# A change to a kernel

A Trainium2 kernel in raw Bass. Each change is traced through the code before it is run; then its result is given, and at the end why.

## The inputs

From the reference program:

~~~python
kernel_name = 'mk_xattn_seq_d2_seqx_r4_7123b8'
~~~

The reference program's inputs, by name, type and shape:

~~~text
x: float32 [8, 112, 512]
ctx_2048: float32 [8, 375, 512]
mask_Bx1xSxS2_ff0: float32 [8, 1, 112, 375]
L0_xattn_Wq: float32 [512, 512]
L0_xattn_bq: float32 [512]
L0_xattn_Wk: float32 [512, 128]
L0_xattn_bk: float32 [128]
L0_xattn_Wv: float32 [512, 128]
L0_xattn_bv: float32 [128]
L0_xattn_Wo: float32 [512, 512]
L0_xattn_bo: float32 [512]
L0_xattn_gamma: float32 [512]
L0_xattn_beta: float32 [512]
L1_xattn_ln1_scale: float32 [512]
L1_xattn_ln1_offset: float32 [512]
L1_xattn_wq1: float32 [512, 2048]
L1_xattn_bq1: float32 [2048]
L1_xattn_wk1: float32 [512, 2048]
L1_xattn_bk1: float32 [2048]
L1_xattn_wv1: float32 [512, 2048]
L1_xattn_bv1: float32 [2048]
L1_xattn_wo1: float32 [2048, 512]
L1_xattn_bo1: float32 [512]
L1_xattn_bias_k1: float32 [1, 1, 16, 128]
L1_xattn_bias_v1: float32 [1, 1, 16, 128]
L1_xattn_ln2_scale: float32 [512]
L1_xattn_ln2_offset: float32 [512]
L1_xattn_wq2: float32 [512, 2048]
L1_xattn_bq2: float32 [2048]
L1_xattn_wk2: float32 [512, 2048]
L1_xattn_bk2: float32 [2048]
L1_xattn_wv2: float32 [512, 2048]
L1_xattn_bv2: float32 [2048]
L1_xattn_wo2: float32 [2048, 512]
L1_xattn_bo2: float32 [512]
L1_xattn_bias_k2: float32 [1, 1, 16, 128]
L1_xattn_bias_v2: float32 [1, 1, 16, 128]
L1_xattn_ln_mlp_scale: float32 [512]
L1_xattn_ln_mlp_offset: float32 [512]
L1_xattn_w_fc1: float32 [512, 2048]
L1_xattn_b_fc1: float32 [2048]
L1_xattn_w_fc2: float32 [2048, 512]
L1_xattn_b_fc2: float32 [512]
~~~

## The kernel

This version passes the check below. Parts that the changes do not touch are left out, as marked.

~~~python
from contextlib import ExitStack
import concourse.bass as bass
from concourse import mybir
F32 = mybir.dt.float32
F32R = mybir.dt.float32r
ALU = mybir.AluOpType
ACT = mybir.ActivationFunctionType
AX_X = mybir.AxisListType.X
P = 128
B, L, S, D = 8, 112, 375, 512
HALVES = 2
HB = B // HALVES
T = HB * L
DC = D // P
SC = 3
KC = S // SC
SK = S + 1
NH0, HD0 = 32, 16
C0 = 4
HPC = NH0 // C0
KV2 = 2
ATT = 2
NH1, HD1 = 16, 128
G1 = 4
HPG = NH1 // G1
GW = HPG * HD1
NG = ATT * G1
MLPG = 4
# ... lines 29 to 32 left out
PJ, SCR, TP = 3, 2, 2
def places(names):
    return {n: i for i, n in enumerate(names)}
def padded(n):
    return -(-n // PJ) * PJ
def pre_units(half):
    names = [("n", 0, s) for s in range(SC) if half == 0] + [("vt", 0)]
    for b in range(HB):
        if b + 1 < HB:
            names += [("n", b + 1, s) for s in range(SC) if half == 0] + [("vt", b + 1)]
        names.append(("v", b))
    return names
def pre_mids(half):
    names = [("n", 0, s) for s in range(SC) if half == 0] + [("vt", 0)]
    for b in range(HB):
        names += [("n", b + 1, s) for s in range(SC) if half == 0 and b + 1 < HB] + [("v", b)]
        names += [("vt", b + 1)] if b + 1 < HB else []
    return names
def group_units():
    names = [("q", h) for h in range(HPG)]
    for b in range(HB):
        names += [("k", b, 0), ("k", b, 1), ("k", b, 2)]
        if b == HB - 1:
            names += [("v", 0, h) for h in range(HPG)]
# ... lines 57 to 63 stand in the diff
GU = places(group_units())
GM = places([n for n in group_units() if n[0] != "o"])
# ... lines 66 to 71 stand in the diff
pj_at, mid_at = 0, 0
for half in range(HALVES):
    at, mid = {"pre": pj_at}, {"pre": mid_at}
    at["prime"] = at["pre"] + padded(len(PRE[half]))
    mid["prime"] = mid["pre"] + len(PRE[half])
    at["chunk"], mid["chunk"] = at["prime"] + 12, mid["prime"] + 2 + HPC // 2
    at["w0"], mid["w0"] = at["chunk"] + C0 * PJ_CU, mid["chunk"] + C0 * MID_CU
    pj_at, mid_at = at["w0"] + padded(HB), mid["w0"]
    for a in range(ATT):
        at["ln", a], mid["ln", a] = pj_at, mid_at
        at["g", a], mid["g", a] = pj_at + padded(HB), mid_at + HB
        pj_at, mid_at = at["g", a] + G1 * PJ_GU, mid["g", a] + G1 * MID_GU
    at["ln", ATT], mid["ln", ATT] = pj_at, mid_at
    at["mlp"], mid["mlp"] = pj_at + padded(HB), mid_at + HB
    pj_at = at["mlp"] + MLPG * padded(MLP_U[half])
    mid_at = mid["mlp"] + MLPG * (HPG + (SC if half == 0 else 0))
    at["end"] = pj_at
    PJ_AT.append(at)
# ... lines 90 to 94 left out
SC_A = C0 * SC_CU + 4
SC_H = SC_A + NG * SC_GU
TP_CU = HB * HPC + 2 * HB + HB
TP_A = C0 * TP_CU
TP_H = TP_A + NG * SC_GU
TM_CU = TP_CU - 2 * HB
TM_A = C0 * TM_CU
TM_H = TM_A + NG * SC_GU
O_CU = 2 * HB
O_H = C0 * O_CU
C1 = C0 + 1
B_Q0, B_G, B_M = 1, 1 + C1, 1 + C1 + 2 * NG
WB_H = B_M + MLPG
FREE_B = WB_H - 1
WK_H = C1 + NG
WO_H = 1 + NG + MLPG
RAW_X = 2
RAW_C = RAW_X + DC
RAW_W0 = RAW_C + 2 * C1
RAW_A = RAW_W0 + DC
RAW_GU = 4 * DC
RAW_M = RAW_A + NG * RAW_GU
RAW_H = RAW_M + MLPG * 2 * DC
assert RAW_H % 2 == 0
PRM_LN = NG * 16
PRM_B1 = PRM_LN + 3 * 8
PRM_C = PRM_B1 + 16
PRM_N = PRM_C + 2 + C0 * 3
CUR_A = 1 + 2 * C0
CUR_H = CUR_A + NG + MLPG
CHAIN_H, STD_H = 2 * HB + 5 * (ATT + 1), HB + ATT + 1
ST_H = (2 + NG) * HB
# ... lines 127 to 132 stand in the diff
for n in range(HB * HPC):
    TP_ORDER.append(("probs", n))
    if n >= 9 and n % 4 == 1:
# ... lines 136 to 145 left out
def xattn_program(nc, x, x_t, ctx_t, mask, wq0, wk0, wv0, wo0, wq, wk, wv, wo, w1, w2,
                  bias_v, bv, prm_in, rows_in, out):
    bx_dram = nc.dram_tensor("bx_scratch", (NG, 3, HPG * GW), F32, kind="Internal").ap()
    ctx_dram = nc.dram_tensor("ctx_copy", (D, HB, S), F32, kind="Internal").ap()
    nat_dram = nc.dram_tensor("nat_scratch", (B, KC, NAT), F32, kind="Internal").ap()
    with ExitStack() as ctx:
# ... lines 152 to 157 left out
        nat = sb("nat", [P, NAT], F32R)
# ... lines 159 to 171 left out
        bx = sb("bx", [P, GW], F32R)
        ex = sb("ex", [P, L2], F32R)
# ... lines 174 to 191 left out
        qo_hi, qo_lo = qo[:, 0:HPG, :], qo[:, HPG:2 * HPG, :]
# ... lines 193 to 206 left out
        stage = [[rr[:, 0:NAT], qo[:].rearrange("p h t -> p (h t)")[:, 0:NAT]], [rr[:, 0:NAT], rr[:, NAT:2 * NAT]]]
        pj = [ctx.enter_context(nc.psum_tensor(f"pj{i}", [P, 512], F32)) for i in range(PJ)]
# ... lines 209 to 211 left out
        pj_ready, pj_mid, pj_free = sem("pj_ready"), sem("pj_mid"), sem("pj_free")
# ... lines 213 to 226 left out
        nat_out = [sem("nat_out0"), sem("nat_out1")]
        nat_in, ex_in, bx_in = sem("nat_in"), sem("ex_in"), sem("bx_in")
        cur_ready, sel_zero, sel_ready = sem("cur_ready"), sem("sel_zero"), sem("sel_ready")
        v0c_ready, kbias_hi = sem("v0c_ready"), sem("kbias_hi")
# ... lines 231 to 240 left out
        pool_passed, dve_passed, pe_passed, sp_passed, act_passed = (
            sem("pool_passed"), sem("dve_passed"), sem("pe_passed"), sem("sp_passed"), sem("act_passed"))
        first_ctx = [t[:, 0:DC * S].rearrange("p (c n) -> p c n", c=DC) for t in (xacc, probs_flat)]
        came = [[first_ctx[b % 2] for b in range(HB)], [ctx_lo[:, :, b, 0:S].bitcast(F32) for b in range(HB)]]
        rows8 = probs_flat[0:NG, 0:3 * GW].rearrange("p (r n) -> p r n", r=3)
        block = ctx.enter_context(nc.Block())
        @block.sync
        def _(sp):
            sp.dma_start(prm, prm_in).then_inc(setup_dma, 16)
            sp.dma_start(rows8[:, 0, :], bias_v).then_inc(setup_dma, 16)
            sp.dma_start(rows8[:, 1, :], bv).then_inc(setup_dma, 16)
            def load(n, src, shape):
                slot = n % 2
                dst = raw[:, slot, 0:shape[0] * shape[1]]
                if shape[0] > 1:
                    dst = dst.rearrange("p (c n) -> p c n", c=shape[0])
                sp.wait_ge(raw_free[slot], n // 2 + 1)
                sp.dma_start(dst, src).then_inc(raw_ready[slot], 16)
            def load_rows(n, w, rows, cols):
                for c in range(DC):
                    load(n + c, w[rows + c * P:rows + (c + 1) * P, cols:cols + GW], (1, GW))
            for hf in range(HALVES):
# ... lines 263 to 296 stand in the diff
                    gtp = hf * TP_H + TP_A + ag * SC_GU
                    def store_extra(b):
                        sp.wait_ge(tp_free, gtp + b * HPG + HPG + TP)
                        cols = slice(b % 2 * L, b % 2 * L + L)
                        for r, part in enumerate((pt_hi, pt_hi, pt_lo)):
                            sp.dma_start(ex[r * HPG:(r + 1) * HPG, cols].bitcast(F32),
                                         part[KC:KC + 1, :, (SC - 1) * L:SC * L].bitcast(F32)).then_inc(ex_in, 16)
                    if ag == 0:
                        sp.wait_ge(bx_out, 48)
                    else:
                        sp.wait_ge(pj_ready, (at["g", (ag - 1) // G1] + (ag - 1) % G1 * PJ_GU) + GU["v", 1, HPG - 1] + 1)
                    sp.sem_inc(sp_passed, 1)
# ... lines 309 to 331 stand in the diff
                    sp.sem_inc(sp_passed, 1)
                    for b in range(HB):
                        sp.dma_start(came[1][b], ctx_dram[:, b, :].rearrange("(c p) n -> p c n", p=P)).then_inc(ctx_in[b], 16)
                for m in range(MLPG):
# ... lines 336 to 345 stand in the diff
        @block.gpsimd
        def _(pool):
            nc.gpsimd.memset(ident[:], 0.0).then_inc(setup_pool, 1)
            nc.gpsimd.memset(eps[:, 0:1], EPS0)
# ... lines 350 to 355 stand in the diff
            nc.gpsimd.affine_select(out=ident[:], in_=ident[:], compare_op=ALU.not_equal, fill=1.0,
                                    base=0, pattern=[[-1, P]], channel_multiplier=1).then_inc(setup_pool, 1)
            for s in raw_free:
                pool.sem_inc(s, 1)
            def split_free(n, shape, hi, lo, signal, k, done):
# ... lines 361 to 365 left out
                pool.sem_inc(pool_passed, 1)
# ... lines 367 to 370 left out
                pool.sem_inc(raw_free[slot], 1)
# ... lines 372 to 382 left out
            for hf in range(HALVES):
# ... lines 384 to 386 left out
                pool.wait_ge(pj_free, PJ_AT[hf]["pre"] + PJ)
                for c in range(DC):
                    split_free(base + RAW_X + c, (1, T), h_hi[:, c, :], h_lo[:, c, :], tok_ready, 1, hf * DC + c + 1)
                for c in range(C1):
                    columns0(base + RAW_C + 2 * c, "b", [f[:, 0:D] for f in flat["b"]], 1, free_b + c, use_b + B_Q0 + c)
                    columns0(base + RAW_C + 2 * c + 1, "k", flat["k"], 1, hf * WK_H + c, hf * WK_H + c)
                weights(base + RAW_W0, "o", hf * WO_H, hf * WO_H)
                def queries1(ag):
                    weights(base + RAW_A + ag * RAW_GU + DC, "b", free_b + C1 + 2 * ag, use_b + B_G + 2 * ag)
                def keys1(ag):
                    weights(base + RAW_A + ag * RAW_GU, "k", hf * WK_H + C1 + ag, hf * WK_H + C1 + ag)
                keys1(0)
                queries1(0)
                for ag in range(NG):
                    gb = base + RAW_A + ag * RAW_GU
                    weights(gb + 2 * DC, "o", hf * WO_H + 1 + ag, hf * WO_H + 1 + ag)
                    weights(gb + 3 * DC, "b", free_b + C1 + 2 * ag + 1, use_b + B_G + 2 * ag + 1)
                    if ag + 1 < NG:
                        keys1(ag + 1)
                        queries1(ag + 1)
                for m in range(MLPG):
                    mb = base + RAW_M + m * 2 * DC
                    weights(mb, "b", free_b + C1 + 2 * NG + m, use_b + B_M + m)
                    weights(mb + DC, "o", hf * WO_H + 1 + NG + m, hf * WO_H + 1 + NG + m)
        @block.tensor
        def _(pe):
            def three(dst, lhs, rhs, first, last):
# ... lines 414 to 419 left out
            def natural(half, b, base, k=1):
                pe.wait_ge(ctx_in[b], half * 16 + 16)
                for s in range(SC):
                    pe.wait_ge(pj_free, base + s + 1)
                    for c in range(DC):
                        last = transpose(pj[(base + s) % PJ][0:KC, c * P:(c + 1) * P],
                                         came[half][b][:, c, s * KC:(s + 1) * KC], P)
                    last.then_inc(pj_ready, k if s == SC - 1 else 1)
            def q_stage(base, use):
                for h in range(HPG):
# ... lines 430 to 436 left out
                    last.then_inc(pj_ready, 1)
            def out_part(base, use, unit, b, src, ready=None, pad=1):
                pe.wait_ge(pj_free, base + unit + 1)
                for h in range(HPG):
                    if b == 0:
                        pe.wait_ge(w_ready["o"], use * DC + h + 1)
                    if ready is not None:
                        ready(h)
                    last = three(pj[unit % PJ][0:L, :],
                                 [s[:, h, b * L:(b + 1) * L] for s in src],
                                 (w_hi["o"][:, h, :], w_lo["o"][:, h, :]), h == 0, h == HPG - 1)
                last.then_inc(pj_ready, pad)
            def ln_stage(base, nl):
                for b in range(HB):
# ... lines 451 to 454 left out
                    last.then_inc(pj_ready, 3 if b == HB - 1 else 1)
            pe.wait_ge(setup_dve, 1)
            for hf in range(HALVES):
                at, pre = PJ_AT[hf], PRE[hf]
                pjb = at["pre"]
                def values_t(b):
# ... lines 461 to 468 left out
                    last.then_inc(pj_ready, 1)
                def values(b):
# ... lines 471 to 473 left out
                    pe.sem_inc(pe_passed, 1)
# ... lines 475 to 477 left out
                    last.then_inc(pj_ready, 1 if b < HB - 1 else 1 + padded(len(pre)) - len(pre))
# ... lines 479 to 488 left out
                pe.sem_inc(pe_passed, 1)
                def queries0(base, unit, use, chunks):
# ... lines 491 to 496 left out
                    if chunks[-1] == DC - 1:
                        last.then_inc(pj_ready, 1)
                def keys0(base, unit, use, b, chunks):
# ... lines 500 to 505 left out
                    if chunks[-1] == DC - 1:
                        last.then_inc(pj_ready, 1)
                def place(base, q, unit, j):
# ... lines 509 to 514 left out
                    last.then_inc(pj_ready, 3 if j == HPC - 1 else 1)
# ... lines 516 to 530 left out
                with pe.Fori(0, C0) as c8:
# ... lines 532 to 543 left out
                    def weigh0(u, s):
                        if u == 0:
                            pe.wait_ge(v0c_ready, (hf * C0 + c8) * 2 + 2)
# ... lines 547 to 555 left out
                    def four_transpose0(u):
# ... lines 557 to 559 left out
                        pe.sem_inc(pe_passed, 1)
# ... lines 561 to 564 left out
                    def out_transpose0(b):
                        unit = tp_unit("batch", b)
                        pe.wait_ge(o_nat_ready, (hf * C0 + c8) * HB + b + 1)
# ... lines 568 to 601 left out
                for b in range(HB):
                    out_part(at["w0"], hf * WO_H, b, b, ot0, pad=3 if b == HB - 1 else 1)
                def attend(a, g):
                    ag = hf * NG + a * G1 + g
                    gpj = at["g", a] + g * PJ_GU
# ... lines 607 to 609 left out
                    use_k, use_o = hf * WK_H + C1 + a * G1 + g, hf * WO_H + 1 + a * G1 + g
                    def keys1(b, h):
                        unit = GU["k", b, h]
                        pe.wait_ge(pj_free, gpj + unit + 1)
# ... lines 614 to 619 left out
                        last.then_inc(pj_ready, 1)
                    def scores1(b, h):
                        n = b * HPG + h
                        pe.wait_ge(pj_free, gpj + GU["k", b, h] + 1 + PJ)
                        pe.wait_ge(exp_ready, gsc + n + 1)
                        three(scores[n % SCR][0:L, 0:SK],
                              [q[:, h, b * L:(b + 1) * L] for q in (qo_hi, qo_lo)],
                              (k_hi[:, h, :], k_lo[:, h, :]), True, True).then_inc(sc_ready, 1)
                    def transpose1(b, h):
                        n = b * HPG + h
                        pe.wait_ge(norm_ready, ag * SC_GU + n + 1)
                        pe.wait_ge(tp_free, gtp + n + 1)
                        for s in range(SC):
                            last = transpose(tp[n % TP][0:KC + 1, s * L:(s + 1) * L],
                                             probs[0:L, h, s * KC:(s + 1) * KC + 1], L)
                        last.then_inc(tp_ready, 1)
# ... lines 636 to 642 stand in the diff
                            last = three(pj[unit % PJ][:, 0:T],
                                         [n[0:KC, s, c * P:(c + 1) * P] for n in nat_parts],
                                         [p[0:KC, :, s * L:(s + 1) * L] for p in pt_parts], s == 0, s == SC - 1)
                        last.then_inc(pj_ready, 1)
                    def values1(pair, h):
                        unit = GU["v", pair, h]
                        pe.wait_ge(pj_free, gpj + unit + 1)
                        dst = pj[unit % PJ][:, 0:L2]
                        for c in range(DC):
                            if h == 0:
                                pe.wait_ge(pj_free, gpj + GU["r", 2 * pair + 1, c] + 1 + PJ)
                                if pair == 0:
                                    pe.wait_ge(w_ready["b"], (use_b + 1) * DC + c + 1)
                            three(dst, [w["b"][:, c, h * P:(h + 1) * P] for w in (w_hi, w_lo)],
                                  [r[:, c, h, :] for r in r_parts], c == 0, False)
                        if h == 0:
# ... lines 659 to 665 stand in the diff
                            if b % 2 == 0:
                                pe.wait_ge(pj_free, gpj + GU["v", b // 2, h] + 1 + PJ)
                        out_part(gpj, use_o, GU["o", b], b, (qo_hi, qo_lo), ready)
                    q_stage(gpj, use_b)
                    for b in range(HB):
# ... lines 671 to 688 left out
                            weigh1(b - 1, 0)
                        scores1(b, 2)
                        if b > 0:
# ... lines 692 to 704 stand in the diff
                    out1(3)
                for a in range(ATT):
                    ln_stage(at["ln", a], hf * NL + a)
                    pe.wait_ge(pj_free, at["g", a] + PJ)
                    pe.sem_inc(pe_passed, 1)
                    with pe.Fori(0, G1) as g:
                        attend(a, g)
                ln_stage(at["ln", ATT], hf * NL + ATT)
                pe.wait_ge(pj_free, at["mlp"] + PJ)
                pe.sem_inc(pe_passed, 1)
# ... lines 715 to 728 stand in the diff
                act.wait_ge(ready, n)
                if bias is None:
                    i = nc.scalar.activation(dst, src, ACT.Copy)
                else:
                    i = nc.scalar.activation(dst, src, ACT.Identity, bias=bias)
# ... lines 734 to 745 left out
                                             ACT.Copy).then_inc((ln_hi, pj_mid)[k], 1)
            def split_ctx(half, b):
                act.wait_ge(ctx_in[b], half * 16 + 16)
# ... lines 749 to 755 stand in the diff
            def load_ctx(b):
                act.dma_start(came[0][b], ctx_t[:, b, :].rearrange("(c p) n -> p c n", p=P)).then_inc(ctx_in[b], 16)
            load_ctx(0)
            for n in "bk":
                act.sem_inc(w_free[n], 1)
            act.wait_ge(setup_bv, 2 + 2 * HPG)
            load_ctx(1)
            for r, f in enumerate((flat["o"][0], flat["o"][1], flat["o"][0])):
                act.dma_start(bx_dram[:, r, :], f[0:NG, :].bitcast(F32)).then_inc(bx_out, 16)
            act.sem_inc(out_done, 16)
            for hf in range(HALVES):
                at, mid, pre = PJ_AT[hf], MID_AT[hf], PRE[hf]
                pjb = at["pre"]
                act.wait_ge(out_done, hf * 16 + 16)
                act.sem_inc(act_passed, 1)
                def values_t(b):
                    move(vt, pj[pre["vt", b] % PJ][:, 0:SK], pj_ready, pjb + pre["vt", b] + 1, mid=pj_mid)
                def values(b):
                    move(v0[0][0:KC, b * SC:(b + 1) * SC, :],
                         pj[pre["v", b] % PJ][0:KC, 0:SC * P].rearrange("p (s n) -> p s n", s=SC),
                         pj_ready, pjb + pre["v", b] + 1, mid=pj_mid)
                def nat0(b):
                    split_ctx(0, b)
                    natural(0, b, pjb + pre["n", b, 0])
# ... lines 780 to 785 left out
                for b in range(HB):
                    if b + 1 < HB and hf == 0:
                        nat0(b + 1)
                    if b + 1 < HB:
                        act.wait_ge(pj_ready, pjb + pre["v", b] + 1)
# ... lines 791 to 793 left out
                def queries0(base, unit):
                    act.wait_ge(pj_ready, base + unit + 1)
                    act.sem_inc(w_free["b"], 1)
                    nc.scalar.activation(q0_split[0], pj[unit % PJ][:, 0:T], ACT.Identity,
                                         bias=cur[:, 1:2]).then_inc(pj_mid, 1)
                def keys0(base, unit, b):
                    move(k0[b % 2], pj[unit % PJ][:, 0:SK], pj_ready, base + unit + 1,
                         bias=cur[:, 2:3], mid=pj_mid)
                def placed(base, unit, j):
                    move(qo[:, j, :], pj[unit % PJ][:, 0:T], pj_ready, base + unit + 1, mid=pj_mid)
# ... lines 804 to 808 left out
                                         accum_out=row_sum[0:L, b % 2, j:j + 1]).then_inc(exp_ready, 1)
                ppj = at["prime"]
                act.wait_ge(bx_out, 48)
# ... lines 812 to 818 stand in the diff
                keys0(ppj, PR_KEYS, 0)
                placed(ppj, PR_PLACED + 1, 1)
                placed(ppj, PR_PLACED + 3, 3)
# ... lines 822 to 826 left out
                with act.Fori(0, C0) as c8:
# ... lines 828 to 839 left out
                    for n in range(SC_CU):
# ... lines 841 to 843 left out
                        move(pt0[n // 4 % 2][0][0:KC, n % 4, :], tp[unit % TP][0:KC, 0:SC * L], tp_ready,
                             ctp + unit + 1, mid=tp_mid)
                        exps0(csc, n + 3)
                        if j == 1:
# ... lines 848 to 850 left out
                            if b == HB - 2:
                                act.sem_inc(w_free["k"], 1)
# ... lines 853 to 865 left out
                act.sem_inc(w_free["k"], 1)
                act.wait_ge(exp_ready, hf * SC_H + SC_A + SCR)
                act.dma_start(tmp[0][0:L, :], rows_in[0:1, 0:D].partition_broadcast(L)).then_inc(bo_in, 16)
                for b in range(HB):
                    act.dma_start(xa[0:L, b, :], x[(hf * HB + b) * L:(hf * HB + b + 1) * L, :]).then_inc(x_in[b], 16)
                act.dma_start(probs_flat[0:L, D:3 * D],
# ... lines 872 to 877 stand in the diff
                    gsc = hf * SC_H + SC_A + (a * G1 + g) * SC_GU
                    gtp = hf * TP_H + TP_A + (a * G1 + g) * SC_GU
                    def keys1(b, h):
                        unit = GU["k", b, h]
                        move(k_hi[:, h, 0:S], pj[unit % PJ][:, 0:S], pj_ready, gpj + unit + 1,
                             bias=cur[:, 4 + h:5 + h], mid=pj_mid)
                        if b == HB - 1 and h == HPG - 1:
                            act.sem_inc(w_free["k"], 1)
# ... lines 886 to 891 left out
                    def split_p(b, h):
                        n = b * HPG + h
                        if h == 0:
                            act.wait_ge(ex_in, 16 + (ag * HB + b) * 48)
                        move(pt_hi[0:KC + 1, h, :], tp[n % TP][0:KC + 1, 0:SC * L], tp_ready,
                             gtp + n + 1, mid=tp_mid)
                    def weigh1(b, c):
                        unit = GU["r", b, c]
# ... lines 900 to 905 stand in the diff
                             gpj + unit + 1, bias=cur[:, 12 + h:13 + h], mid=pj_mid)
                        if pair == 1 and h == HPG - 1:
                            act.sem_inc(w_free["b"], 1)
                    act.wait_ge(cur_ready, hf * CUR_H + CUR_A + a * G1 + g + 1)
                    for h in range(HPG):
                        if h == 2:
                            act.wait_ge(bias_added, hf * 16 + a * HB + 2 * HB)
                        if h == 3:
                            act.wait_ge(pj_free, gpj + 1 + PJ)
                        act.wait_ge(pj_ready, gpj + h + 1)
                        nc.scalar.activation(tmp[h % 3][:, 0:T], pj[h % PJ][:, 0:T], ACT.Identity,
                                             bias=cur[:, h:h + 1], scale=SCALE1).then_inc(pj_mid, 1)
                    act.sem_inc(w_free["b"], 1)
                    for b in range(HB):
# ... lines 920 to 923 left out
                        if b > 0:
                            split_p(b - 1, 0)
                            split_p(b - 1, 1)
# ... lines 927 to 931 left out
                        if b > 0:
                            split_p(b - 1, 2)
                            split_p(b - 1, 3)
# ... lines 935 to 944 left out
                    for h in range(HPG):
                        split_p(HB - 1, h)
# ... lines 947 to 950 left out
                for a in range(ATT):
# ... lines 952 to 954 left out
                    ln_std(hf * CHAIN_H + a * 5 + (2 * HB + 4), slice(0, HB), 1)
# ... lines 956 to 959 left out
                ln_std((hf + 1) * CHAIN_H - 1, slice(0, HB), 1)
                ln_stage(hf * NL + ATT)
                for m in range(MLPG):
                    mpj = at["mlp"] + m * padded(MLP_U[hf])
                    act.wait_ge(cur_ready, hf * CUR_H + CUR_A + NG + m + 1)
                    for h in range(HPG):
                        act.wait_ge(pj_free, mpj + h + 1)
                        if h == 2:
                            act.wait_ge(bias_added, hf * 16 + 16)
                        act.wait_ge(pj_ready, mpj + h + 1)
                        nc.scalar.activation(tmp[h % 3][:, 0:T], pj[(mpj + h) % PJ][:, 0:T], ACT.Gelu,
# ... lines 971 to 978 stand in the diff
        @block.vector
        def _(dve):
            def lo_of(dst, src, hi, mid, n, signal, k=1, bias=None):
                dve.wait_ge(mid, n)
                if bias is None:
                    i = nc.vector.tensor_tensor(dst, src, hi.bitcast(F32), ALU.subtract)
                else:
                    i = nc.vector.scalar_tensor_tensor(dst, src, bias, hi.bitcast(F32), ALU.add, ALU.subtract)
# ... lines 987 to 989 left out
            def ln_stage(base, chain, sd, rows, nl, st, mid0, par):
                nc.vector.tensor_copy(ln_cur, par).then_inc(ln_par, 1)
                dve.wait_ge(stats_ready, st + HB)
                dve.sem_inc(dve_passed, 1)
# ... lines 994 to 1003 left out
                for b in range(HB):
                    bank = pj[b % PJ]
                    dve.wait_ge(pj_ready, base + b + 1)
# ... lines 1007 to 1013 left out
                    for k in range(2):
                        c = slice(2 * k, 2 * k + 2)
# ... lines 1016 to 1021 left out
                dve.wait_ge(rows_ready, rows + 16)
                for b in range(HB):
                    nc.vector.tensor_tensor(xa[0:L, b, :], xa[0:L, b, :], tmp[2][0:L, :], ALU.add).then_inc(bias_added, 1)
            def out_part(base, unit, b, pad=1, stat=True):
                dve.wait_ge(pj_ready, base + unit + 1)
                if b == HB - 1:
                    dve.sem_inc(w_free["o"], 1)
                nc.vector.tensor_tensor(xa[0:L, b, :], pj[unit % PJ][0:L, :], xa[0:L, b, :],
                                        ALU.add).then_inc(pj_free, pad)
                if stat:
                    dve.wait_ge(pj_free, base + unit + pad + PJ)
                    dve.sem_inc(dve_passed, 1)
                    ln_stat(b)
            def q_stage(base, mid0, done0):
                for h in range(HPG):
                    dve.wait_ge(pj_mid, mid0 + h + 1)
                    nc.vector.tensor_copy(qo_hi[:, h, :], tmp[h % 3][:, 0:T]).then_inc(qh_done, 1)
                    lo_of(qo_lo[:, h, :], tmp[h % 3][:, 0:T], qo_hi[:, h, :], qh_done, done0 + h + 1, pj_free)
            def natural(half, b, base, mid0, k=1):
                for s in range(SC):
                    hi = stage[half][b % 2][0:KC, s * D:(s + 1) * D]
                    lo = stage[half][b % 2][0:KC, (SC + s) * D:(SC + s + 1) * D]
                    lo_of(lo, pj[(base + s) % PJ][0:KC, :], hi, pj_mid, mid0 + s + 1, pj_free, k if s == SC - 1 else 1)
            def split_ctx(half, b, seen):
                if half == 1:
                    dve.wait_ge(pj_ready, seen)
                lo_of(ctx_lo[:, :, b, 0:S], came[half][b], ctx_hi[:, :, b, 0:S],
                      ctx_hi_ready, half * HB + b + 1, ctx_ready)
            dve.wait_ge(setup_pool, 2)
            dve.sem_inc(pj_free, PJ)
            dve.sem_inc(max_ready, SCR)
            dve.sem_inc(exp_ready, SCR)
            dve.sem_inc(tp_free, TP)
            dve.sem_inc(ex_in, 16)
# ... lines 1056 to 1060 left out
            for h in range(HPG):
                at = h * GW + h * P
                row = rows8[:, 2, h * P:(h + 1) * P]
                nc.vector.tensor_copy(flat["o"][0][0:NG, at:at + P], row).then_inc(setup_bv, 1)
                dve.wait_ge(setup_bv, 2 + 2 * h)
                nc.vector.tensor_tensor(flat["o"][1][0:NG, at:at + P], row, flat["o"][0][0:NG, at:at + P].bitcast(F32),
                                        ALU.subtract).then_inc(setup_bv, 1)
            dve.sem_inc(setup_bv, 1)
            dve.wait_ge(setup_dve, 1)
            for hf in range(HALVES):
                at, mid, pre = PJ_AT[hf], MID_AT[hf], PRE[hf]
                pjb, midb = at["pre"], mid["pre"]
                def values_t_out(b):
                    dve.wait_ge(pj_mid, midb + PRE_MID[hf]["vt", b] + 1)
                    dve.wait_ge(pj_free, pjb + pre["vt", b] + PJ)
                    dve.sem_inc(pj_free, 1)
                def nat0(b):
                    split_ctx(0, b, pjb + pre["n", b, SC - 1] + 1)
                    natural(0, b, pjb + pre["n", b, 0], midb + PRE_MID[hf]["n", b, 0])
# ... lines 1080 to 1082 left out
                for b in range(HB):
                    if b + 1 < HB:
                        if hf == 0:
                            nat0(b + 1)
                        values_t_out(b + 1)
                    lo_of(v0[1][0:KC, b * SC:(b + 1) * SC, :],
                          pj[pre["v", b] % PJ][0:KC, 0:SC * P].rearrange("p (s n) -> p s n", s=SC),
# ... lines 1090 to 1096 stand in the diff
                    heads = ident[:, kv * 64:kv * 64 + 64].rearrange("p (j d) -> p j d", d=HD0)
                    for e in range(2):
                        for r in range(2):
                            to = 32 * kv + 64 * r + 16 * e
# ... lines 1101 to 1111 left out
                def placed(base, unit, m, j):
                    if j % 2 == 1:
                        dve.wait_ge(pj_mid, m + j // 2 + 1)
                        dve.wait_ge(pj_free, base + unit + PJ)
                        dve.sem_inc(pj_free, 3 if j == HPC - 1 else 1)
                    else:
                        dve.wait_ge(pj_ready, base + unit + 1)
                        nc.vector.tensor_copy(qo[:, j, :], pj[unit % PJ][:, 0:T]).then_inc(pj_free, 1)
                def max0(csc, n):
                    b, j = n // HPC % HB, n % HPC
                    dve.wait_ge(sc_ready, csc + n + 1)
                    dve.sem_inc(dve_passed, 1)
# ... lines 1124 to 1136 left out
                with dve.Fori(0, C0) as c8:
# ... lines 1138 to 1142 left out
                    ob = hf * (C0 * HB) + c8 * HB
# ... lines 1144 to 1159 left out
                    def out0(b):
                        n = tp_unit("batch", b)
                        dst = [o[:, bass.ds(c8, 1), b * L:(b + 1) * L].rearrange("p c l -> p (c l)") for o in ot0]
                        lo_of(dst[1], tp[n % TP][:, 0:L], dst[0], tp_mid,
                              ctm + tp_mid_unit("batch", b) + 1, tp_free, bias=cur[:, 0:1])
                    def chunk_operands():
# ... lines 1166 to 1168 left out
                        for e, v in enumerate(v0):
                            nc.vector.tensor_copy(
                                v0c[0:KC, :, :, e * HD0:(e + 1) * HD0],
                                v[0:KC, :, bass.ds(c8 * (KV2 * HD0), KV2 * HD0)].bitcast(F32).rearrange(
                                    "p n (k d) -> p n k d", d=HD0)).then_inc(v0c_ready, 1)
# ... lines 1174 to 1210 left out
                for b in range(HB):
# ... lines 1212 to 1217 left out
                    dve.sem_inc(dve_passed, 1)
# ... lines 1219 to 1231 left out
                    dve.sem_inc(dve_passed, 1)
                    ln_stat(b)
                def attend(a, g):
                    ag = hf * NG + a * G1 + g
                    gpj, gmid = at["g", a] + g * PJ_GU, mid["g", a] + g * MID_GU
# ... lines 1237 to 1255 left out
                    def split_p(b, h):
                        n = b * HPG + h
                        if h == 0:
                            dve.wait_ge(ex_in, 16 + (ag * HB + b) * 48)
                        lo_of(pt_lo[0:KC + 1, h, :], tp[n % TP][0:KC + 1, 0:SC * L],
                              pt_hi[0:KC + 1, h, :], tp_mid, gtm + n + 1, tp_free)
                    def weigh1(b, c):
                        name, cols = ("r", b, c), slice(b % 2 * L, b % 2 * L + L)
                        lo_of(r_parts[1][:, c, :, cols],
                              pj[GU[name] % PJ][:, 0:T].rearrange("p (h l) -> p h l", l=L),
                              r_parts[0][:, c, :, cols], pj_mid, gmid + GM[name] + 1, pj_free)
                    def values1(pair, h):
                        name, cols = ("v", pair, h), slice(pair * L2, (pair + 1) * L2)
                        lo_of(qo_lo[:, h, cols], pj[GU[name] % PJ][:, 0:L2], qo_hi[:, h, cols], pj_mid,
                              gmid + GM[name] + 1, pj_free, bias=cur[:, 12 + h:13 + h])
                    def out1(b):
                        out_part(gpj, GU["o", b], b)
                    dve.wait_ge(pj_ready, gpj + 1)
# ... lines 1274 to 1277 left out
                    dve.wait_ge(kbias_hi, ag + 1)
                    nc.vector.tensor_tensor(k_lo[:, :, S:SK], kb, k_hi[:, :, S:SK].bitcast(F32), ALU.subtract)
                    q_stage(gpj, gmid, (hf * (NG + MLPG) + a * G1 + g) * HPG)
                    for b in range(HB):
# ... lines 1282 to 1287 left out
                        if b > 0:
                            split_p(b - 1, 0)
                            split_p(b - 1, 1)
# ... lines 1291 to 1296 left out
                        if b > 0:
                            split_p(b - 1, 2)
                            split_p(b - 1, 3)
# ... lines 1300 to 1307 left out
                        norm1(b, 2)
                        if b > 0:
                            max1(b, 3)
# ... lines 1311 to 1322 stand in the diff
                    out1(3)
                for a in range(ATT):
                    ln_stage(at["ln", a], hf * CHAIN_H + a * 5 + 2 * HB, hf * STD_H + a + HB,
# ... lines 1326 to 1331 left out
                         prm[:, PRM_LN + 16:PRM_LN + 24])
                for m in range(MLPG):
                    mpj = at["mlp"] + m * padded(MLP_U[hf])
                    mmid = mid["mlp"] + m * (HPG + (SC if hf == 0 else 0))
# ... lines 1336 to 1346 stand in the diff
    from concourse.bass_utils import run_bass_kernel_spmd
    i = {k: np.asarray(v) for k, v in inputs.items()}
    L0, L1 = "L0_xattn_", "L1_xattn_"
# ... lines 1350 to 1359 left out
    def rep_keys(a):
        s = a.shape[:-1]
        twice = np.repeat(a.reshape(*s, C0, 1, KV2, 1, HD0), 2, axis=-2)
# ... lines 1363 to 1367 left out
    bq0, bk0, bv0 = (a.reshape(C0, P) for a in (i[L0 + "bq"], rep_keys(i[L0 + "bk"]), rep_kv(i[L0 + "bv"])))
    next_chunk = [(c + 1) % C0 for c in range(C0)]
    first_two = np.stack([bq0[0], bk0[0]], axis=1)
    per_chunk = np.stack([bv0, bq0[next_chunk], bk0[next_chunk]], axis=1).reshape(C0 * 3, P).T
    prm = np.concatenate([per_group, *norms, columns(i[L1 + "b_fc1"], 16), first_two, per_chunk], axis=1)
    rows = np.concatenate([i[L0 + "bo"], i[L0 + "gamma"], i[L0 + "beta"], i[L1 + "bo1"], i[L1 + "bo2"],
                           i[L1 + "b_fc2"]]).reshape(1, 6 * D)
    arrays = {
        "x": tokens, "x_t": tokens.T, "ctx_t": i["ctx_2048"].transpose(2, 0, 1),
        "mask": i["mask_Bx1xSxS2_ff0"].reshape(B, L, S),
        "wq0": and_first(i[L0 + "Wq"]), "wk0": and_first(rep_keys(i[L0 + "Wk"])), "wv0": i[L0 + "Wv"], "wo0": i[L0 + "Wo"],
# ... lines 1379 to 1382 left out
        "prm": prm, "rows": rows,
# ... lines 1384 to 1393 left out
~~~

## The check

Each version is built for the chip and then run in the instruction-level simulator with its race detector on. The run must end, and the outputs must be finite and agree with the reference within bounds. A version can fail by a data race, a semaphore race, a deadlock, NaN or inf, wrong values, a read of memory that it has not written, or a refusal by the build. The simulator fills memory that was never written with NaN and refuses most reads of bytes that still belong to an earlier tile.

## Change 1, to the kernel above

~~~diff
--- before.py
+++ after.py
@@ -57,7 +57,7 @@
         names.append(("k", b, 3))
         if b > 0:
             names += [("r", b - 1, c) for c in range(DC)]
-    names += [("o", 0)] + [("r", HB - 1, c) for c in range(DC)] + [("o", 1)]
+    names += [("o", 0), ("o", 1)] + [("r", HB - 1, c) for c in range(DC)]
     return names + [("v", 1, h) for h in range(HPG)] + [("o", 2), ("o", 3)]
 PRE = [places(pre_units(half)) for half in range(HALVES)]
 PRE_MID = [places(pre_mids(half)) for half in range(HALVES)]
@@ -66,6 +66,7 @@
 PJ_GU, MID_GU = len(GU), len(GM)
 PJ_CU, MID_CU = 15, 9
 MLP_U = [HPG + HB + SC, HPG + HB]
+MLP_O = [HPG + SC, HPG]
 MLP_PAD = [padded(n) - n for n in MLP_U]
 assert PJ_GU % PJ == 0
 PJ_AT, MID_AT = [], []
@@ -127,6 +128,7 @@
 NL = ATT + 1
 AT_ON = HB * S
 AT_OT = AT_ON + P + 1
+ROWS = (slice(0, L), slice(L, KC))
 RH = DC * HPG * L2
 NAT = 2 * SC * D
 TP_ORDER = []
@@ -263,34 +265,35 @@
                 base, at = hf * RAW_H, PJ_AT[hf]
                 def store_nat(half, b, freed):
                     sp.wait_ge(pj_free, freed + PJ)
-                    sp.dma_start(nat_dram[half * HB + b], stage[half][b % 2][0:KC, :].bitcast(F32)).then_inc(nat_out[b % 2], 16)
-                def load_nat(b):
-                    sp.dma_start(nat[0:KC, :].bitcast(F32), nat_dram[hf * HB + b]).then_inc(nat_in, 16)
+                    for rows in ROWS:
+                        sp.dma_start(nat_dram[half * HB + b, rows, :],
+                                     stage[half][b % 2][rows, :].bitcast(F32)).then_inc(nat_out[b % 2], 16)
                 def load_q(ag):
                     load_rows(base + RAW_A + ag * RAW_GU + DC, wq, ag // G1 * D, ag % G1 * GW)
                 def load_k(ag):
                     load_rows(base + RAW_A + ag * RAW_GU, wk, ag // G1 * D, ag % G1 * GW)
+                def load_chunk(c):
+                    load(base + RAW_C + 2 * c, wq0[:, c * P:(c + 1) * P].rearrange("(c p) n -> p c n", p=P), (DC, P))
+                    load(base + RAW_C + 2 * c + 1, wk0[:, c * P:(c + 1) * P].rearrange("(c p) n -> p c n", p=P), (DC, P))
                 for i in range(2):
                     load(base + i, wv0[2 * i * P:(2 * i + 2) * P, :].rearrange("(c p) n -> p c n", p=P), (2, P))
                 for c in range(DC):
                     load(base + RAW_X + c, x_t[c * P:(c + 1) * P, hf * T:(hf + 1) * T], (1, T))
                 if hf == 0:
+                    load_chunk(0)
                     for b in range(HB):
                         store_nat(0, b, at["pre"] + PRE[0]["n", b, SC - 1] + 1)
                     sp.dma_start(ctx_dram, ctx_t[:, HB:B, :]).then_inc(ctx_copied, 16)
+                else:
+                    store_nat(1, HB - 1, PJ_AT[0]["mlp"] + (MLPG - 1) * padded(MLP_U[0]) + HPG + SC)
+                    load_chunk(0)
                 sp.wait_ge(out_done, hf * 16 + 16)
                 sp.dma_start(mask_v, mask[hf * HB:(hf + 1) * HB, :, :].rearrange("b p n -> p b n")).then_inc(mask_in, 16)
-                for c in range(C1):
-                    load(base + RAW_C + 2 * c, wq0[:, c * P:(c + 1) * P].rearrange("(c p) n -> p c n", p=P), (DC, P))
-                    load(base + RAW_C + 2 * c + 1, wk0[:, c * P:(c + 1) * P].rearrange("(c p) n -> p c n", p=P), (DC, P))
+                for c in range(1, C1):
+                    load_chunk(c)
                 load_rows(base + RAW_W0, wo0, 0, 0)
                 load_k(0)
                 load_q(0)
-                sp.wait_ge(v0c_ready, (hf + 1) * C0 * 2)
-                for n in nat_out:
-                    sp.wait_ge(n, (hf + 1) * HB // 2 * 16)
-                sp.sem_inc(sp_passed, 1)
-                load_nat(0)
                 for ag in range(NG):
                     a, g = divmod(ag, G1)
                     gpj = at["g", a] + g * PJ_GU
@@ -309,23 +312,14 @@
                     sp.dma_start(bx[0:3 * HPG, :].bitcast(F32), bx_dram[ag].rearrange("r (h n) -> (r h) n", h=HPG)).then_inc(bx_in, 16)
                     load_rows(base + RAW_A + ag * RAW_GU + 2 * DC, wo, ag * GW, 0)
                     load_rows(base + RAW_A + ag * RAW_GU + 3 * DC, wv, a * D, g * GW)
-                    for b in range(2):
-                        store_extra(b)
-                        sp.wait_ge(pj_ready, gpj + GU["r", b, DC - 1] + 1)
-                        sp.sem_inc(sp_passed, 1)
-                        load_nat(b + 1)
+                    store_extra(0)
+                    store_extra(1)
                     sp.wait_ge(pj_ready, gpj + GU["v", 0, HPG - 1] + 1)
                     store_extra(2)
                     if ag + 1 < NG:
                         load_k(ag + 1)
-                    sp.wait_ge(pj_ready, gpj + GU["r", 2, DC - 1] + 1)
-                    sp.sem_inc(sp_passed, 1)
-                    load_nat(3)
                     store_extra(3)
                     if ag + 1 < NG:
-                        sp.wait_ge(pj_ready, gpj + GU["r", 3, DC - 1] + 1)
-                        sp.sem_inc(sp_passed, 1)
-                        load_nat(0)
                         load_q(ag + 1)
                 if hf == 0:
                     sp.wait_ge(ctx_copied, 16)
@@ -336,10 +330,8 @@
                     mb = base + RAW_M + m * 2 * DC
                     load_rows(mb, w1, 0, m * GW)
                     if m > 0 and hf == 0:
-                        store_nat(1, m - 1, at["mlp"] + m * padded(MLP_U[0]))
+                        store_nat(1, m - 1, at["mlp"] + (m - 1) * padded(MLP_U[0]) + HPG + SC)
                     load_rows(mb + DC, w2, m * GW, 0)
-                if hf == 0:
-                    store_nat(1, HB - 1, at["mlp"] + MLPG * padded(MLP_U[0]))
             for s in ctx_in:
                 sp.wait_ge(s, 16 * HALVES)
             sp.wait_ge(out_done, 16 * (HALVES + 1))
@@ -350,6 +342,8 @@
             nc.gpsimd.memset(eps[:, 1:2], EPS1)
             nc.gpsimd.memset(ctx_hi[:, :, :, S:SK].bitcast(F32), 0.0)
             nc.gpsimd.memset(ctx_lo[:, :, :, S:SK].bitcast(F32), 0.0)
+            nc.gpsimd.memset(bx[:].bitcast(F32), 0.0)
+            nc.gpsimd.memset(ex[:].bitcast(F32), 0.0)
             for f in flat["o"]:
                 nc.gpsimd.memset(f[0:NG, :].bitcast(F32), 0.0)
             pool.wait_ge(setup_pool, 1)
@@ -636,7 +630,7 @@
                     def weigh1(b, c):
                         unit = GU["r", b, c]
                         if c == 0:
-                            pe.wait_ge(nat_in, (ag * HB + b + 1) * 16)
+                            pe.wait_ge(nat_in, (ag * HB + b + 1) * 32)
                             pe.wait_ge(tp_free, gtp + b * HPG + HPG + TP)
                         pe.wait_ge(pj_free, gpj + unit + 1)
                         for s in range(SC):
@@ -659,7 +653,7 @@
                             pe.wait_ge(ex_in, 16 + (ag * HB + 2 * pair + 2) * 48)
                             if pair == 0:
                                 pe.wait_ge(bx_in, ag * 16 + 16)
-                        nc.tensor.matmul(dst, bx[0:3 * HPG, h * P:(h + 1) * P], ex[0:3 * HPG, :],
+                        nc.tensor.matmul(dst, bx[:, h * P:(h + 1) * P], ex[:],
                                          start=False, stop=True).then_inc(pj_ready, 1)
                     def out1(b):
                         def ready(h):
@@ -692,13 +686,16 @@
                             weigh1(b - 1, 1)
                             scores1(b, 3)
                             weigh1(b - 1, 2)
+                            if b == HB - 1:
+                                transpose1(b, 0)
+                                transpose1(b, 1)
                             weigh1(b - 1, 3)
-                    for h in range(HPG):
-                        transpose1(HB - 1, h)
                     out1(0)
+                    transpose1(HB - 1, 2)
+                    transpose1(HB - 1, 3)
+                    out1(1)
                     for c in range(DC):
                         weigh1(HB - 1, c)
-                    out1(1)
                     for h in range(HPG):
                         values1(1, h)
                     out1(2)
@@ -715,14 +712,14 @@
                 for m in range(MLPG):
                     mpj = at["mlp"] + m * padded(MLP_U[hf])
                     q_stage(mpj, hf * WB_H + B_M + m)
+                    if hf == 0:
+                        natural(1, m, mpj + HPG, 1)
                     for b in range(HB):
                         def ready2(h):
                             if b == 0:
                                 pe.wait_ge(pj_free, mpj + h + 1 + PJ)
-                        out_part(mpj, hf * WO_H + 1 + NG + m, HPG + b, b, (qo_hi, qo_lo), ready2,
-                                 pad=1 if b < HB - 1 or hf == 0 else 1 + MLP_PAD[hf])
-                    if hf == 0:
-                        natural(1, m, mpj + HPG + HB, 1 + MLP_PAD[0])
+                        out_part(mpj, hf * WO_H + 1 + NG + m, MLP_O[hf] + b, b, (qo_hi, qo_lo), ready2,
+                                 pad=1 if b < HB - 1 else 1 + MLP_PAD[hf])
         @block.scalar
         def _(act):
             def move(dst, src, ready, n, bias=None, mid=None):
@@ -749,7 +746,7 @@
                 nc.scalar.activation(ctx_hi[:, :, b, 0:S], came[half][b], ACT.Copy).then_inc(ctx_hi_ready, 1)
             def natural(half, b, base):
                 if b > 1:
-                    act.wait_ge(nat_out[b % 2], (half * HB // 2 + b // 2) * 16)
+                    act.wait_ge(nat_out[b % 2], (half * HB // 2 + b // 2) * 32)
                 for s in range(SC):
                     move(stage[half][b % 2][0:KC, s * D:(s + 1) * D], pj[(base + s) % PJ][0:KC, :],
                          pj_ready, base + s + 1, mid=pj_mid)
@@ -812,7 +809,7 @@
                 if hf == 0:
                     act.sem_inc(w_free["o"], 1)
                 for n in nat_out:
-                    act.wait_ge(n, (hf + 1) * HB // 2 * 16)
+                    act.wait_ge(n, (hf + 1) * HB // 2 * 32)
                 act.sem_inc(act_passed, 1)
                 act.wait_ge(cur_ready, hf * CUR_H + 1)
                 queries0(ppj, PR_Q)
@@ -872,6 +869,12 @@
                               rows_in[0:1, D:3 * D].partition_broadcast(L)).then_inc(rows_ready, 16)
                 for b in range(HB):
                     ln_std(hf * CHAIN_H + 2 * b + 1, slice(b, b + 1), 0)
+                def load_nat(b):
+                    for rows in ROWS:
+                        act.dma_start(nat[rows, :].bitcast(F32), nat_dram[hf * HB + b, rows, :]).then_inc(nat_in, 16)
+                act.wait_ge(v0c_ready, (hf + 1) * C0 * 2)
+                act.sem_inc(act_passed, 1)
+                load_nat(0)
                 def attend(a, g):
                     ag = hf * NG + a * G1 + g
                     gpj, gmid = at["g", a] + g * PJ_GU, mid["g", a] + g * MID_GU
@@ -900,6 +903,8 @@
                         move(r_parts[0][:, c, :, b % 2 * L:b % 2 * L + L],
                              pj[unit % PJ][:, 0:T].rearrange("p (h l) -> p h l", l=L),
                              pj_ready, gpj + unit + 1, mid=pj_mid)
+                        if c == DC - 1:
+                            load_nat((b + 1) % HB)
                     def values1(pair, h):
                         unit = GU["v", pair, h]
                         move(qo_hi[:, h, pair * L2:(pair + 1) * L2], pj[unit % PJ][:, 0:L2], pj_ready,
@@ -971,8 +976,8 @@
                                              bias=cur[:, h:h + 1]).then_inc(pj_mid, 1)
                     act.sem_inc(w_free["b"], 1)
                     if hf == 0:
+                        natural(1, m, mpj + HPG)
                         split_ctx(1, m)
-                        natural(1, m, mpj + HPG + HB)
                 act.wait_ge(pj_free, at["end"] + PJ)
                 act.dma_start(out[hf * T:(hf + 1) * T, :].rearrange("(b p) n -> p b n", p=L),
                               xa[0:L, :, :]).then_inc(out_done, 16)
@@ -1090,7 +1095,7 @@
                           v0[0][0:KC, b * SC:(b + 1) * SC, :], pj_mid, midb + PRE_MID[hf]["v", b] + 1, pj_free,
                           1 if b < HB - 1 else 1 + padded(len(pre)) - len(pre))
                 for n in nat_out:
-                    dve.wait_ge(n, (hf + 1) * HB // 2 * 16)
+                    dve.wait_ge(n, (hf + 1) * HB // 2 * 32)
                 nc.vector.memset(place_sel.bitcast(F32), 0.0).then_inc(sel_zero, 1)
                 dve.wait_ge(sel_zero, hf + 1)
                 for kv in range(KV2):
@@ -1311,12 +1316,14 @@
                             weigh1(b - 1, 2)
                             norm1(b, 3)
                             weigh1(b - 1, 3)
-                    for h in range(HPG):
-                        split_p(HB - 1, h)
+                    split_p(HB - 1, 0)
+                    split_p(HB - 1, 1)
                     out1(0)
+                    split_p(HB - 1, 2)
+                    split_p(HB - 1, 3)
+                    out1(1)
                     for c in range(DC):
                         weigh1(HB - 1, c)
-                    out1(1)
                     for h in range(HPG):
                         values1(1, h)
                     out1(2)
@@ -1336,11 +1343,12 @@
                     dve.wait_ge(pj_ready, mpj + 1)
                     nc.vector.tensor_copy(cur[:, 0:HPG], prm[:, PRM_B1 + m * HPG:PRM_B1 + (m + 1) * HPG]).then_inc(cur_ready, 1)
                     q_stage(mpj, mmid, (hf * (NG + MLPG) + m + NG) * HPG)
+                    if hf == 0:
+                        natural(1, m, mpj + HPG, mmid + HPG)
                     for b in range(HB):
-                        out_part(mpj, HPG + b, b, pad=1 if b < HB - 1 or hf == 0 else 1 + MLP_PAD[hf], stat=False)
-                    if hf == 0:
-                        split_ctx(1, m, mpj + HPG + HB + SC)
-                        natural(1, m, mpj + HPG + HB, mmid + HPG, 1 + MLP_PAD[0])
+                        out_part(mpj, MLP_O[hf] + b, b, pad=1 if b < HB - 1 else 1 + MLP_PAD[hf], stat=False)
+                        if b == 0 and hf == 0:
+                            split_ctx(1, m, mpj + HPG + SC)
 def kernel(**inputs):
     import numpy as np
     import concourse.bacc as bacc
~~~

### Trace

1. Hunks in order.
- `group_units`: `("o", 1)` moves before the last four `r` units. Same set, so PJ_GU and MID_GU are unchanged.
- `MLP_O = [7, 4]`: PSUM units of the MLP output parts. `ROWS`: partitions 0:112 and 112:125.
- SP: `store_nat` becomes two DMAs (32 on `nat_out`); `load_nat` leaves SP; `load_chunk(0)` moves earlier; `store_nat(1, 3)` moves into half 1; the MLP stores wait for other `pj_free` counts.
- Pool: memsets of `bx` and `ex`.
- PE: the `nat_in` wait is scaled by 32; the matmul takes all of `bx` and `ex`; transposes of batch 3 and outputs of batches 0 and 1 are reordered; MLP `natural` goes before the outputs.
- ACT: `nat_out` waits scaled; `load_nat` is added once per half and after every `weigh1(b, DC - 1)`; `natural` goes before `split_ctx`.
- DVE: `nat_out` wait scaled, `split_p`/`out1` reordered, MLP `natural` and `split_ctx` reordered.

2. Unit order. PE ends with out 0, transposes 2 and 3, out 1, `weigh1(3, c)`, `values1(1, h)`. GU gives o0, o1, r3, v1. DVE drains o0, o1, r3, v1. `pj_ready` and `pj_free` counts therefore match the banks. `values1` still waits for `pj_free` at `GU["r", 3, c]`. Consistent.

3. Can the early transposes jam? `transpose1(3, 0)` has n = 12 and waits `tp_free >= gtp+13`. With TP = 2 seeded, that needs 11 splits, and batch 2's splits precede it on ACT and DVE. Transpose 14 needs split 12. DVE runs `split_p(HB - 1, 0)` before `out1(0)`, so no cycle appears. Can `pt_hi` be overwritten while `weigh1(2, 3)` reads it? ACT's final splits come after its batch 2 `r` moves, and the last of those waits for `pj_ready` of that unit. The exact place of that move is in left-out lines, but the DVE lines show `weigh1(b - 1, 3)` before `split_p(HB - 1, 0)`.

4. Full-height matmul. `bx` is [128, GW] and `ex` is [128, L2]; 128 contraction rows are legal. Rows 0:12 come from DMA. Rows 12:128 come from `nc.gpsimd.memset(bx[:].bitcast(F32), 0.0)` and its twin for `ex`, before `affine_select` raises `setup_pool`. DVE waits `setup_pool` 2 before seeding `pj_free` and `tp_free`. The extra rows contribute 0·0. No unwritten bytes.

5. Stores. Each `store_nat` adds 32 to one of two semaphores. After half 0's two batches per parity the count is 64 = `(0+1) * 4 // 2 * 32`. In MLP m = 2, ACT waits `(2 + 1) * 32` = 96, met by `store_nat(1, 0)` issued at m = 1. The waits ask for full counts. `ROWS` covers 0:125 = KC.

6. MLP. In half 0 q uses units 0-3, `natural` 4-6, outputs 7-10, and 11 units pad to 12. PE's last output adds `1 + MLP_PAD[0]` = 2, as does DVE's. `mmid + HPG` matches ACT's four gelus before `natural`. PE reads `came[1][m]`, which is `ctx_lo`, before DVE overwrites it: DVE's `split_ctx` waits `pj_ready` at `mpj + 4 + 3`. The store for m − 1 waits `(m-1)*12 + 7 + PJ`, the end of that `natural`. These counts hold.

7. Early `load_chunk(0)`. Raw load 6 (slot 0) waits `raw_free >= 4`, meaning load 4 was consumed; Pool's `split_free` does that without waiting for these stores, as far as printed. In half 1 the loads for x wait on Pool, which waits on the end of half 0; `store_nat(1, 3)` follows and ACT and DVE wait for it at `prime`. No cycle is visible.

8. `nat` is a single buffer. Within one group, is reload safe? ACT issues `load_nat((b + 1) % HB)` after the move that waited `pj_ready` of unit `("r", b, 3)`, so PE has finished reading `nat`. PE then waits `(ag * HB + b + 1) * 32`. Group 0: b = 0 wants 32, one load. b = 1 wants 64, two loads. b = 3 wants 128. Its reload of batch 0 makes 160, which group 1's b = 0 wants. Middle group ag = 3, b = 2: wants 15·32, and 15 loads have been issued. Correct inside half 0.

9. Last group of half 0, ag = 7, NG = 8. Before the change, SP reloaded batch 0 only under `if ag + 1 < NG`, so a half had 1 + 3·8 + 7 = 32 loads. Now the call in `weigh1` is guarded only by `if c == DC - 1`, so after ag = 7, b = 3 a 33rd load is issued. Half 0 contributes 33 loads, or 1056.

10. Half 1. ACT runs `act.wait_ge(v0c_ready, ...)`, then `load_nat(0)`: load 34, ending at 1088. PE's first wait there has ag = 8, b = 0: (32 + 1)·32 = 1056. The surplus load alone reaches that. That wait does not show that load 34 has written nat_dram[4] into `nat`. For b = 1 the wait is 1088, met by load 34, while load 35 with batch 1's rows is the one needed. Every half 1 wait is one load behind.

11. Could another line order load 34 before PE's reads? ACT issues it before `attend`, and PE depends on later ACT work. By itself that orders only issue. The Trainium skill's DMA page says a DMA's data has landed only when its full semaphore count is seen, and that same-queue DMAs are not ordered in their writes. No printed line waits for 1088 before the b = 0 read. Left-out lines are unchanged, and the old code had no such surplus to account for.

12. There is a write-write case too. Nobody waits for 1056 before ACT issues load 34, since in half 0 PE's greatest wait is 32·32 = 1024. Loads 33 and 34 both write partitions 0:112 and 112:125 of `nat` with no wait on `nat_in` between them. This pair is met first, at the issue of load 34. It also leaves the 1056 wait open to increments of either load, a semaphore race, but that surfaces later at PE's wait. Wrong values could follow if timing allowed.

13. Weighing. Reordering, padding, memsets and split stores hold by count. The unguarded reload at the end of half 0 puts `nat_in` one load ahead in half 1, on every schedule. The forecast is a data race on `nat`: first between the surplus load and half 1's first load, then between loads and PE's reads. The semaphore race ranks second.

Verdict before the run: it fails with a data race (chance of passing: 4 in 100).

### Result

The version failed with a semaphore race.

~~~text
SemaphoreRace: PE (I-8742) waits for semaphore $134 nat_in >= 1056, which can be met by Activation (I-12339) (incremented it to 1056) and also by Activation (I-12929) (incremented it to 1088): on hardware the wait may pass after either.
~~~

## Trying a fix

Step 9 found the surplus load; steps 10 and 12 give the message's mechanism: I-12339 is load 33, reaching 1056; I-12929 is load 34, reaching 1088; I-8742 is PE's first half 1 wait. The repair issues exactly four `nat` loads per group.

~~~diff
--- before.py
+++ after.py
@@ -875,5 +875,4 @@
                 act.wait_ge(v0c_ready, (hf + 1) * C0 * 2)
                 act.sem_inc(act_passed, 1)
-                load_nat(0)
                 def attend(a, g):
                     ag = hf * NG + a * G1 + g
@@ -904,6 +903,6 @@
                              pj[unit % PJ][:, 0:T].rearrange("p (h l) -> p h l", l=L),
                              pj_ready, gpj + unit + 1, mid=pj_mid)
-                        if c == DC - 1:
-                            load_nat((b + 1) % HB)
+                        if c == DC - 1 and b + 1 < HB:
+                            load_nat(b + 1)
                     def values1(pair, h):
                         unit = GU["v", pair, h]
@@ -912,4 +911,5 @@
                         if pair == 1 and h == HPG - 1:
                             act.sem_inc(w_free["b"], 1)
+                    load_nat(0)
                     act.wait_ge(cur_ready, hf * CUR_H + CUR_A + a * G1 + g + 1)
                     for h in range(HPG):
~~~

Each group now loads batch 0 at its start and batches 1 to 3 after `weigh1`: 32 loads, 1024 counts per half. Half 1's first load makes 1056, as PE expects. ACT's wait for the previous group's last `r` unit precedes the reload, so `nat` stays protected. The later issue adds no wait on PE's reads. What remains is a fault in half 1 that the stop may have hidden. Chance of passing: 86 in 100.

The patched version passed the check.

The run confirms that the semaphore race is gone and that no other fault showed in half 1; the patched version was not run on a chip. The patch cures the fault: no load is left uncollected in either half. It gives up the early reload of batch 0 after batch 3's `r` moves, which now follows the rest of the group. Four loads issued inside every group are not the only repair: a guard on the last group's reload alone would also leave 1 + 7·4 + 3 = 32 loads per half. ACT's calls of `attend` and of `weigh1` for batch 3 stand in left-out lines; that ACT runs them in PE's order is inferred from the printed PE and DVE lines, and the counts 1056 and 1088 in the message agree with it. The other hunks were not tested alone.

## Why change 1 failed

The rule: an increment that a wait did not count, and that could meet the wait in place of one it counted, is safe only if it is ordered after the wait or after the increments counted. ACT observed neither before half 1's `load_nat(0)`. Before the change, SP's `if ag + 1 < NG` held back that reload.

A chip would be exposed too (not run): PE could read old or half-written `nat`. The Trainium skill's DMA page warns of this for DMAs sharing a semaphore.

The trace in hindsight. Steps 9 and 10 reach the cause. Steps 12 and 13 go wrong in ranking: step 12 says the two writes to `nat` are "met first, at the issue of load 34" and that the semaphore race "surfaces later at PE's wait". The run reported the wait and named no write pair.

It was assumed, without support, that the checker would report two loads issued by Activation into the same bytes before the wait. The queue alone does not order a write after an earlier write, but here ACT waits `out_done >= 32`, for the output store that it issued after load 33 on the same queue, before it issues load 34, so load 33's writes have landed by then.

For PE's read, the code already gave the order: `pe.wait_ge(nat_in, (ag * HB + b + 1) * 32)` stands before the matmuls that read `nat`. Two loads able to meet that wait is the semaphore race itself, found before the read. The patched version has neither the surplus load nor the write pair.

To carry over. When a prefetch loses its last-trip guard, count the loads per outer pass against the cumulative waits of the next pass. If an uncollected load lets a later load, ordered neither after the wait nor after the increments it counted, meet the same wait, rank the semaphore race at that wait ahead of the data race on the read behind it.
